# Set-up phase of a raw-semaphore hyperbolic block plus LSTM: the layer-norm statistics ring, PSUM placement and timing of the conditioning matmuls, and reuse of the q/k/v linear buffers

A Trainium2 kernel in raw Bass, reviewed for correctness before it was run.

## The reference

~~~python
import numpy as np
import jax
import jax.numpy as jnp
def _softmax(x, axis=-1):
    return jax.nn.softmax(x, axis=axis)
def _gelu(x):
    return jax.nn.gelu(x, approximate=True)
def _silu(x):
    return jax.nn.silu(x)
def _sigmoid(x):
    return jax.nn.sigmoid(x)
def _layernorm(x, axis=-1, eps=1e-05):
    m = jnp.mean(x, axis=axis, keepdims=True)
    v = jnp.var(x, axis=axis, keepdims=True)
    return (x - m) / jnp.sqrt(v + eps)
def _scatter_add(tgt, idx, src, axis=0):
    return tgt.at[idx].add(src)
def _segment_sum(src, seg, n):
    return jax.ops.segment_sum(src, seg, n)
kernel_name = 'mk_cond_resid_d2_seqx_r4_fb6a28'
def setup_inputs(seed: int=0):
    np.random.seed(seed)
    _w = jnp.asarray
    def _rec_inputs():
        import jax
        import jax.numpy as jnp
        _rk = jax.random.key(seed)
        x = -5.13e-06 + 0.01765 * jax.random.normal(jax.random.fold_in(_rk, 1), (4, 512, 256), jnp.float32)
        _lenS = 512 - jax.random.randint(jax.random.fold_in(_rk, 7), (4,), 0, max(1, 512 // 4) + 1, jnp.int32)
        _lenS2 = 512 - jax.random.randint(jax.random.fold_in(_rk, 8), (4,), 0, max(1, 512 // 4) + 1, jnp.int32)
        cond_1024 = 0.0061147 + 1.02565 * jax.random.normal(jax.random.fold_in(_rk, 11), (4, 256), jnp.float32)
        return (x, cond_1024)
    x, cond_1024 = _rec_inputs()
    def _L0_cond_setup():
        import math
        import jax, jax.numpy as jnp
        import numpy as np
        EPS = 1e-07
        MAX_TANH_ARG = 1.0 - 1e-05
        def _norm(x):
            return jnp.sqrt(jnp.sum(x * x, axis=-1, keepdims=True)).clip(EPS)
        def logmap0(x):
            n = _norm(x)
            return jnp.arctanh(jnp.clip(n, EPS, MAX_TANH_ARG)) * x / n
        def expmap0(v):
            n = _norm(v)
            return jnp.tanh(n) * v / n
        def mobius_add(x, y):
            x2 = jnp.sum(x * x, -1, keepdims=True)
            y2 = jnp.sum(y * y, -1, keepdims=True)
            xy = jnp.sum(x * y, -1, keepdims=True)
            num = (1 + 2 * xy + y2) * x + (1 - x2) * y
            den = (1 + 2 * xy + x2 * y2).clip(EPS)
            return num / den
        def plin(x, w, b):
            return expmap0(logmap0(x) @ w + b)
        def layer_norm(x, eps=1e-06):
            m = x.mean(-1, keepdims=True)
            v = ((x - m) ** 2).mean(-1, keepdims=True)
            return (x - m) / jnp.sqrt(v + eps)
        def _beta(a, b):
            return math.exp(math.lgamma(a) + math.lgamma(b) - math.lgamma(a + b))
        D, H, FF = (256, 16, 1024)
        HD = D // H
        BETA_N = _beta(D / 2, 0.5)
        BETA_H = _beta(HD / 2, 0.5)
        def _to_heads(p):
            B, S, _ = p.shape
            t = logmap0(p).reshape(B, S, H, HD) * (BETA_H / BETA_N)
            return expmap0(jnp.transpose(t, (0, 2, 1, 3)))
        def _from_heads(ph):
            B, _, S, _ = ph.shape
            t = logmap0(ph) * (BETA_N / BETA_H)
            t = jnp.transpose(t, (0, 2, 1, 3)).reshape(B, S, D)
            return expmap0(t)
        key = jax.random.key(seed)
        ks = jax.random.split(key, 20)
        B, S = (4, 256)
        x = expmap0(0.02 * jax.random.normal(ks[0], (B, S, D), jnp.float32))
        t_emb = jax.random.normal(ks[1], (B, 1, D), jnp.float32)
        g = lambda k, sh: 0.02 * jax.random.normal(k, sh, jnp.float32)
        return {'x': x, 't_emb': t_emb, 'w_q': g(ks[2], (D, D)), 'b_q': jnp.zeros((D,), jnp.float32), 'w_k': g(ks[3], (D, D)), 'b_k': jnp.zeros((D,), jnp.float32), 'w_v': g(ks[4], (D, D)), 'b_v': jnp.zeros((D,), jnp.float32), 'w_o': g(ks[5], (D, D)), 'b_o': jnp.zeros((D,), jnp.float32), 'w_f1': g(ks[6], (D, FF)), 'b_f1': jnp.zeros((FF,), jnp.float32), 'w_f2': g(ks[7], (FF, D)), 'b_f2': jnp.zeros((D,), jnp.float32), 'w_ada': g(ks[8], (D, 6 * D)), 'b_ada': jnp.zeros((6 * D,), jnp.float32)}
    _L0_cond_all = _L0_cond_setup()
    _L0_cond_in = {k: v for k, v in _L0_cond_all.items() if k in ('w_q', 'b_q', 'w_k', 'b_k', 'w_v', 'b_v', 'w_o', 'b_o', 'w_f1', 'b_f1', 'w_f2', 'b_f2', 'w_ada', 'b_ada')}
    del _L0_cond_all
    def _L1_cond_setup():
        import jax, jax.numpy as jnp
        import numpy as np
        D = 256
        H = 256
        N = 64
        T = 128
        def _lstm(x, h0, Wx, Wh, b):
            xW = jnp.einsum('ntd,dk->tnk', x, Wx) + b
            c0 = jnp.zeros_like(h0)
            Hdim = h0.shape[1]
            def step(carry, xw_t):
                prev_h, prev_c = carry
                a = xw_t + prev_h @ Wh
                i = jax.nn.sigmoid(a[:, 0:Hdim])
                f = jax.nn.sigmoid(a[:, Hdim:2 * Hdim])
                o = jax.nn.sigmoid(a[:, 2 * Hdim:3 * Hdim])
                g = jnp.tanh(a[:, 3 * Hdim:4 * Hdim])
                next_c = f * prev_c + i * g
                next_h = o * jnp.tanh(next_c)
                return ((next_h, next_c), next_h)
            _, hs = jax.lax.scan(step, (h0, c0), xW)
            return jnp.transpose(hs, (1, 0, 2))
        key = jax.random.key(seed)
        k1, k2, k3, k4 = jax.random.split(key, 4)
        x = jax.random.normal(k1, (N, T, D), dtype=jnp.float32)
        h0 = jax.random.normal(k2, (N, H), dtype=jnp.float32)
        Wx = jax.random.normal(k3, (D, 4 * H), dtype=jnp.float32) / np.sqrt(D)
        Wh = jax.random.normal(k4, (H, 4 * H), dtype=jnp.float32) / np.sqrt(H)
        b = jnp.zeros((4 * H,), dtype=jnp.float32)
        return {'x': x, 'h0': h0, 'Wx': Wx, 'Wh': Wh, 'b': b}
    _L1_cond_all = _L1_cond_setup()
    _L1_cond_in = {k: v for k, v in _L1_cond_all.items() if k in ('Wx', 'Wh', 'b')}
    del _L1_cond_all
    return {'x': x, 'cond_1024': cond_1024, 'L0_cond_w_q': _L0_cond_in['w_q'], 'L0_cond_b_q': _L0_cond_in['b_q'], 'L0_cond_w_k': _L0_cond_in['w_k'], 'L0_cond_b_k': _L0_cond_in['b_k'], 'L0_cond_w_v': _L0_cond_in['w_v'], 'L0_cond_b_v': _L0_cond_in['b_v'], 'L0_cond_w_o': _L0_cond_in['w_o'], 'L0_cond_b_o': _L0_cond_in['b_o'], 'L0_cond_w_f1': _L0_cond_in['w_f1'], 'L0_cond_b_f1': _L0_cond_in['b_f1'], 'L0_cond_w_f2': _L0_cond_in['w_f2'], 'L0_cond_b_f2': _L0_cond_in['b_f2'], 'L0_cond_w_ada': _L0_cond_in['w_ada'], 'L0_cond_b_ada': _L0_cond_in['b_ada'], 'L1_cond_Wx': _L1_cond_in['Wx'], 'L1_cond_Wh': _L1_cond_in['Wh'], 'L1_cond_b': _L1_cond_in['b']}
def reference(x, cond_1024, L0_cond_w_q, L0_cond_b_q, L0_cond_w_k, L0_cond_b_k, L0_cond_w_v, L0_cond_b_v, L0_cond_w_o, L0_cond_b_o, L0_cond_w_f1, L0_cond_b_f1, L0_cond_w_f2, L0_cond_b_f2, L0_cond_w_ada, L0_cond_b_ada, L1_cond_Wx, L1_cond_Wh, L1_cond_b):
    import jax
    import jax.numpy as jnp
    def _L0_cond_ref(x, t_emb, w_q, b_q, w_k, b_k, w_v, b_v, w_o, b_o, w_f1, b_f1, w_f2, b_f2, w_ada, b_ada):
        import math
        import jax, jax.numpy as jnp
        import numpy as np
        EPS = 1e-07
        MAX_TANH_ARG = 1.0 - 1e-05
        def _norm(x):
            return jnp.sqrt(jnp.sum(x * x, axis=-1, keepdims=True)).clip(EPS)
        def logmap0(x):
            n = _norm(x)
            return jnp.arctanh(jnp.clip(n, EPS, MAX_TANH_ARG)) * x / n
        def expmap0(v):
            n = _norm(v)
            return jnp.tanh(n) * v / n
        def mobius_add(x, y):
            x2 = jnp.sum(x * x, -1, keepdims=True)
            y2 = jnp.sum(y * y, -1, keepdims=True)
            xy = jnp.sum(x * y, -1, keepdims=True)
            num = (1 + 2 * xy + y2) * x + (1 - x2) * y
            den = (1 + 2 * xy + x2 * y2).clip(EPS)
            return num / den
        def plin(x, w, b):
            return expmap0(logmap0(x) @ w + b)
        def layer_norm(x, eps=1e-06):
            m = x.mean(-1, keepdims=True)
            v = ((x - m) ** 2).mean(-1, keepdims=True)
            return (x - m) / jnp.sqrt(v + eps)
        def _beta(a, b):
            return math.exp(math.lgamma(a) + math.lgamma(b) - math.lgamma(a + b))
        D, H, FF = (256, 16, 1024)
        HD = D // H
        BETA_N = _beta(D / 2, 0.5)
        BETA_H = _beta(HD / 2, 0.5)
        def _to_heads(p):
            B, S, _ = p.shape
            t = logmap0(p).reshape(B, S, H, HD) * (BETA_H / BETA_N)
            return expmap0(jnp.transpose(t, (0, 2, 1, 3)))
        def _from_heads(ph):
            B, _, S, _ = ph.shape
            t = logmap0(ph) * (BETA_N / BETA_H)
            t = jnp.transpose(t, (0, 2, 1, 3)).reshape(B, S, D)
            return expmap0(t)
        ada = t_emb @ w_ada + b_ada
        sh_msa, sc_msa, g_msa, sh_mlp, sc_mlp, g_mlp = jnp.split(ada, 6, axis=-1)
        residual = x
        xn = layer_norm(logmap0(x))
        xm = expmap0(xn * (1 + sc_msa) + sh_msa)
        q = _to_heads(plin(xm, w_q, b_q))
        k = _to_heads(plin(xm, w_k, b_k))
        v = _to_heads(plin(xm, w_v, b_v))
        qt, kt, vt = (logmap0(q), logmap0(k), logmap0(v))
        scores = jnp.einsum('bhqd,bhkd->bhqk', qt, kt) / math.sqrt(HD)
        attn = jax.nn.softmax(scores, axis=-1)
        out_h = expmap0(jnp.einsum('bhqk,bhkd->bhqd', attn, vt))
        attn_out = plin(_from_heads(out_h), w_o, b_o)
        attn_t = g_msa * logmap0(attn_out)
        x = mobius_add(residual, expmap0(attn_t))
        residual = x
        xn = layer_norm(logmap0(x))
        xm = expmap0(xn * (1 + sc_mlp) + sh_mlp)
        ff = plin(plin(xm, w_f1, b_f1), w_f2, b_f2)
        ff_t = g_mlp * logmap0(ff)
        return mobius_add(residual, expmap0(ff_t))
    def _L1_cond_ref(x, h0, Wx, Wh, b):
        import jax, jax.numpy as jnp
        import numpy as np
        D = 256
        H = 256
        N = 64
        T = 128
        def _lstm(x, h0, Wx, Wh, b):
            xW = jnp.einsum('ntd,dk->tnk', x, Wx) + b
            c0 = jnp.zeros_like(h0)
            Hdim = h0.shape[1]
            def step(carry, xw_t):
                prev_h, prev_c = carry
                a = xw_t + prev_h @ Wh
                i = jax.nn.sigmoid(a[:, 0:Hdim])
                f = jax.nn.sigmoid(a[:, Hdim:2 * Hdim])
                o = jax.nn.sigmoid(a[:, 2 * Hdim:3 * Hdim])
                g = jnp.tanh(a[:, 3 * Hdim:4 * Hdim])
                next_c = f * prev_c + i * g
                next_h = o * jnp.tanh(next_c)
                return ((next_h, next_c), next_h)
            _, hs = jax.lax.scan(step, (h0, c0), xW)
            return jnp.transpose(hs, (1, 0, 2))
        return _lstm(x, h0, Wx, Wh, b)
    x = x + _L0_cond_ref(x, cond_1024[:, None, :], L0_cond_w_q, L0_cond_b_q, L0_cond_w_k, L0_cond_b_k, L0_cond_w_v, L0_cond_b_v, L0_cond_w_o, L0_cond_b_o, L0_cond_w_f1, L0_cond_b_f1, L0_cond_w_f2, L0_cond_b_f2, L0_cond_w_ada, L0_cond_b_ada)
    x = x + _L1_cond_ref(x, cond_1024, L1_cond_Wx, L1_cond_Wh, L1_cond_b)
    return x
_drawn_inputs = setup_inputs
def setup_inputs(seed=0):
    import zlib
    import numpy as np
    out = dict(_drawn_inputs(seed))
    spreads = {'L0_cond_b_q': (0.0, 2.0),
     'L0_cond_b_k': (0.0, 2.0),
     'L0_cond_b_v': (0.0, 0.1),
     'L0_cond_b_o': (0.0, 0.1),
     'L0_cond_b_f1': (0.0, 0.1),
     'L0_cond_b_f2': (0.0, 0.1),
     'L0_cond_b_ada': (0.0, 0.1),
     'L1_cond_b': (0.0, 0.1)}
    factors = {'L0_cond_w_q': 127.65, 'L0_cond_w_k': 37.548}
    for name, (base, spread) in spreads.items():
        noise = np.random.default_rng([zlib.crc32(name.encode()), seed]).standard_normal(out[name].shape)
        drawn = base * np.exp(spread * noise) if base else spread * noise
        out[name] = jnp.asarray(drawn.astype(out[name].dtype))
    for name, factor in factors.items():
        out[name] = (out[name] * factor).astype(out[name].dtype)
    return out
~~~

## The kernel before

This version failed with a data race:

~~~text
RaceCondition: Single-core race (core 0)
WRITE(mv6) without proper synchronization with prior op READ(mv6) which is DVE instruction #11, but this WRITE is only synchronized with DVE instructions through #10.
Prior Instruction I-37282 : DVE BNStatsAggregate out=[dt.float32@mv_set:[[32, 128], [1, 2]]] in=[dt.float32@mv6_set:[[12, 128], [1, 6]]] 
Current Instruction I-37284 : DVE BNStats wait:S[s_vchain]>=2 out=[dt.float32@mv6_set:[[12, 128], [1, 6]]] in=[dt.float32@arena_set+512:[[4096, 128], [1, 256]]]  update:S[s_vchain]++1
~~~

Parts that the change does not touch are left out, as marked.

~~~python
import math
from contextlib import ExitStack
import numpy as np
import concourse.bass as bass
from concourse import mybir
F32 = mybir.dt.float32
F16 = mybir.dt.float16
I32 = mybir.dt.int32
ALU = mybir.AluOpType
ACT = mybir.ActivationFunctionType
AX = mybir.AxisListType
B, T, D, H, FF, P = 4, 512, 256, 16, 1024, 128
HD = D // H
KD = D // P
KF = FF // P
NB = T // P
NT = B * NB
HP = H // 2
GC = 4 * D // P
EPS, LN_EPS = 1e-7, 1e-6
MAX_TANH = float(np.float32(1.0 - 1e-5))
REACH = float(np.arctanh(np.float64(MAX_TANH)))
def _beta(a, b):
    return math.exp(math.lgamma(a) + math.lgamma(b) - math.lgamma(a + b))
HEAD = _beta(HD / 2, 0.5) / _beta(D / 2, 0.5)
TINY = 1e-30
QK_UP = 256.0
V_UP = 4096.0
H_UP = 2.0 ** 14
SERIES_BELOW = 0.01
# ... lines 31 to 45 left out
NUMBERS = 800
FIRST = -147
PAUSE = 65
ROW_TILE = 64
SETTLE = 13
HEADS = B * NB * H
RING = 32
ROUND = 16
# ... lines 54 to 56 left out
GATES_AT = (57, 58, 59, 60, 61, 62, 63, 63)
BESIDE, RAISE, HEADS_END = 2750, 4500, 300
# ... lines 59 to 64 left out
HEAD_AT = {head_slot(n): n for n in range(HEADS)}
PM_READ = {"merged": ("m_oc", 1), "rows": ("n_v", 1), "norm": ("n_nfc", 1), "gates": ("n_xc", GC), "out": ("o_s", 1)}
PM_ORDER = [use for slot, rank, use in sorted(
    [(merged_slot(k) + SETTLE, 0, ("merged", k)) for k in range(NT)] +
    [(RING * n - PAUSE + 1, 2, ("rows", n)) for n in range(NT)] +
    [(RING * n - PAUSE + 38, 1, ("norm", n)) for n in range(NT)] +
    [(RING * n - PAUSE + 57, 1, ("gates", n)) for n in range(NT)] +
# ... lines 72 to 85 left out
def bass_hyperbolic_block_then_lstm(nc, x, cond, w_q, b_q, w_k, b_k, w_v, b_v, w_o, b_o, w_f1, b_f1, w_f2, b_f2,
                                    w_ada, b_ada, w_x, w_h, b_l, out):
    ctx = ExitStack()
    with ctx:
        def sb(name, shape, dt=F32):
            return ctx.enter_context(nc.sbuf_tensor(name, shape, dt))
        def sem(name):
            return ctx.enter_context(nc.semaphore(name))
# ... lines 94 to 100 left out
        bf2 = sb("bf2", [P, D])
        blc = sb("blc", [P, GC])
        blc2 = sb("blc2", [P, GC])
        badac = sb("badac", [P, 6 * KD])
        ident = sb("ident", [P, P])
        ident16 = sb("ident16", [P, P], F16)
        ones = sb("ones", [P, P])
        adac = sb("adac", [P, 2 * KD, B])
        rows = sb("rows", [P, 4, D])
        cst = sb("cst", [P, 3, NT])
        big1 = sb("big1", [P, 8])
        sc = sb("sc", [P, NUMBERS])
        unit = sb("unit", [P, GC])
        h0c = sb("h0c", [P, GC, B])
        kap = sb("kap", [P, NT])
        kmn = sb("kmn", [P, NT])
        mv6 = sb("mv6", [P, 2, 6])
        mv = sb("mv", [P, NT, 2])
        mv1 = sb("mv1", [P, 2])
        nfrow = sb("nfrow", [1, P])
        c0T = sb("c0T", [P, KD, B])
        qTs = sb("qTs", [P, NT, HP, P], F16)
        kT = sb("kT", [P, B, HP, T], F16)
        vs = sb("vs", [P, B, NB, H, 2 * HD + 1], F16)
        oT = sb("oT", [P, 2, KD, NB, B, RING])
        xr = sb("xr", [P, 3, D])
        X = sb("X", [P, 3, D])
        hs = sb("hs", [P, 2, KD, B, RING])
        weights = sb("weights", [P, 4, 2, T], F16)
        w32 = sb("w32", [P, 4, T])
        zeros = sb("zeros", [P, D], F16)
        uo = sb("uo", [P, 2, D])
        osq = sb("osq", [P, D])
        oS = sb("oS", [P, D])
        wada = qTs[:, 10:16].rearrange("p n h t -> p (n h t)").bitcast(F32).rearrange("p (k n) -> p k n", k=KD)
        arena = sb("arena", [P, NT * D])
        xin = arena[:].rearrange("p (t d) -> p t d", d=D)
        xw = arena[:, 0:2 * RING * GC * B].rearrange("p (g b t) -> p g b t", g=GC, b=B)
        fT = arena[:, 2048:3072].rearrange("p (c t) -> p c t", c=KF)
        fsq = arena[:, 3072:4096].rearrange("p (c t) -> p c t", c=KF)
# ... lines 141 to 147 left out
        XT = XTf.rearrange("p (k t) -> p k t", k=KD)
# ... lines 149 to 151 left out
        usq = sb("usq", [P, KD, P])
        wh = oT[:, :, :, :, :, :].rearrange("p a k w b t -> p (a k w b t)").rearrange("p (k n) -> p k n", k=KD)
        v32 = osq[:].rearrange("p (h e) -> p h e", h=H)
        early = w32[:, :, :].rearrange("p a t -> p (a t)")
        c0R = early[:, 0:256].rearrange("p (k b t) -> p k b t", k=KD, b=B)
        lin_odd = early[:, 512:1280].rearrange("p (a d) -> p a d", a=3)
        stack = sb("stack", [P, H, 2, 2 * HD], F16)
# ... lines 159 to 172 left out
        psum = ctx.enter_context(nc.psum_tensor("psum", [P, 8, 512], F32))
# ... lines 174 to 197 left out
        HALF_DOWN, HALF_UP, DOWN = 0, 1, 2
# ... lines 199 to 201 left out
        def clip(ch, dst, nsq, w, a, b, done=None):
            g = nc.gpsimd
            ch.link(g.tensor_scalar(a, nsq, TINY, None, ALU.max))
            power(ch, b, a, HALF_DOWN, w)
            last = g.tensor_scalar(dst, b, REACH, 1.0, ALU.mult, ALU.min)
# ... lines 207 to 210 left out
        def row_ratio(ch, n):
# ... lines 212 to 215 left out
            power(ch, one("ta"), nsq, HALF_UP, 1)
            ch.send(g.tensor_scalar(one("nd1"), one("ta"), EPS, None, ALU.max))
            ch.link(g.tensor_scalar(one("nc1"), one("ta"), EPS, MAX_TANH, ALU.max, ALU.min))
            ch.link(g.tensor_scalar(one("tb"), one("nc1"), -1.0, 1.0, ALU.mult, ALU.add))
            power(ch, one("tc"), one("tb"), DOWN, 1)
# ... lines 221 to 232 left out
        def row_scale(ch, done):
            g = nc.gpsimd
            ch.send(g.tensor_scalar(one("la"), one("lE"), -2.0, one("z2"), ALU.mult, ALU.add))
            ch.link(g.tensor_tensor(one("lb"), one("z1"), one("lE"), ALU.add))
            power(ch, one("lc"), one("lb"), DOWN, 1)
            ch.link(g.tensor_scalar(one("L1"), one("la"), one("lc"), one("ly"), ALU.mult, ALU.add))
            ch.link(g.tensor_scalar(one("lam"), one("L1"), one("ndi"), 0.5, ALU.mult, ALU.mult))
            ch.link(g.tensor_tensor(one("ta"), one("ser"), one("lam"), ALU.subtract))
            ch.link(g.tensor_scalar(one("lamf"), one("ta"), one("small"), one("lam"), ALU.mult, ALU.add))
            ch.link(g.tensor_tensor(one("tb"), one("lamf"), one("lamf"), ALU.mult))
            ch.link(g.tensor_scalar(one("tc"), one("tb"), one("varn"), LN_EPS, ALU.mult, ALU.add))
            power(ch, one("ta"), one("tc"), HALF_DOWN, 1)
            g.tensor_tensor(one("kapn"), one("lamf"), one("ta"), ALU.mult).then_inc(done, 1)
        CHUNK = (0, 1, 6, 7, 2, 3, 4, 5)
        UNIT = (0.5,) * 2 + (1.0,) * 2 + (0.5,) * 4
        GROUP_ROWS = (bank[2][:, D:2 * D], bank[3][:, D:2 * D], bank[6][:, 0:D], bank[6][:, D:2 * D])
        GATE_BANKS = ((pA, 0, 4), (pF, 4, 2), (pO, 6, 2))
        def gate_cols(which, r):
            bk, g0, n = GATE_BANKS[which]
            return bk[:, r * n * B * 2:(r + 1) * n * B * 2].rearrange("p (c e) -> p c e", e=2)
        WLOADS = 6
        def lin_of(k):
            return (lin_even, lin_odd)[k % 2]
        FIRST_TILES, LAST_TILES = (0, B), (B, NT)
        W1 = 2 * HD + 1
        def x_of(n):
            return xr[:, n % 3, :]
        def X_of(n):
            return X[:, n % 3, :]
        block = ctx.enter_context(nc.Block())
        @block.sync
        def _(sp):
            sp.dma_start(c0, cond).then_inc(s["ld_c"], 16)
            for j in range(NB):
                sp.dma_start(xin[:, B * j:B * (j + 1), :], x[:, j * P:(j + 1) * P, :].rearrange("b p d -> p b d")).then_inc(s[f"ld_x{j}"], 16)
            for i, w in enumerate((w_q, w_k, w_v)):
                sp.dma_start(wqkv[:, :, i, :], w.rearrange("(k p) n -> p k n", p=P)).then_inc(s["ld_q"], 16)
# ... lines 270 to 290 left out
        def _(pool):
# ... lines 292 to 309 left out
            def values(k):
# ... lines 311 to 313 left out
                g.tensor_tensor(v32, lin_of(k)[:, 2, :].rearrange("p (h e) -> p h e", e=HD),
                                num("fv", H).unsqueeze(2).to_broadcast([P, H, HD]), ALU.mult).then_inc(s["p_v"], 1)
                hold(pool, "p_v", k + 1)
                g.tensor_copy(vh, v32).then_inc(s["p_vh"], 1)
# ... lines 318 to 334 left out
            def merged(k, r):
                F = lambda name: num(name, 2 * H)[:, k % 2 * H:(k % 2 + 1) * H]
# ... lines 337 to 358 left out
            def mobius_arg(ch, p, done):
                N = lambda name: one(name + p)
# ... lines 361 to 366 left out
            def mobius_factors(ch, p, nsq_x, done):
                N = lambda name: one(name + p)
# ... lines 369 to 431 left out
        def _(pe):
# ... lines 433 to 439 left out
            for c in range(2 * KD):
                for kc in range(KD):
                    last = mm(bank[1][:, c * B:(c + 1) * B], wada[:, kc, c * P:(c + 1) * P], c0T[:, kc, :],
                              start=kc == 0, stop=kc == KD - 1)
            last.then_inc(s["adap"], 1)
            def x_turned(k):
# ... lines 446 to 448 left out
                for c in range(KD):
                    last = tr(bank[0][:, c * P:(c + 1) * P], xn[:, c * P:(c + 1) * P], ident[:])
                last.then_inc(s["p_xT"], 1)
            def row_norm(k):
# ... lines 453 to 455 left out
                for c in range(KD):
                    last = mm(bank[1][:, 0:1], usq[:, c, :], ones[:, 0:1], start=c == 0, stop=c == KD - 1)
                last.then_inc(s["p_n"], 1)
            def linears(k):
# ... lines 460 to 464 left out
                for i in range(3):
                    for kc in range(KD):
                        last = mm(bank[2 + i][:, 0:D], uT[:, k % 2, kc, :], wqkv[:, kc, i, :], start=kc == 0, stop=kc == KD - 1,
                                  skip_group_check=True)
                last.then_inc(s["p_mm"], 1)
# ... lines 470 to 476 left out
                last.then_inc(s["p_kT"], 1)
                pe.wait_ge(s["p_hq"], k + 1)
                if k >= 1:
                    pe.wait_ge(s["p_qc"], k)
                for hp in range(HP):
                    last = tr(half_words(7)[:, hp * P:(hp + 1) * P],
                              qstack[:, 2 * hp:2 * hp + 2, :, :].rearrange("p h a e -> p (h a e)"), ident16[:])
                last.then_inc(s["p_qT"], 1)
            def between_turns(turn):
                if turn == 0:
                    pe.wait_ge(s["pk"], 1)
                    tr(bank[6][0:1, 0:P], big1[:, 2:3], ident[:]).then_inc(s["wmax"], 1)
                if turn == 1:
                    pe.wait_ge(s["pk"], 2)
                    mm(bank[6][:, 256:257], ones[0:1, :], big1[0:1, 4:5], start=True, stop=True, skip_group_check=True).then_inc(s["wmax"], 1)
                if 3 <= turn < 7:
                    i, part = turn - 3, (2, 5, 4, 3)[turn - 3]
                    if i == 0:
                        pe.wait_ge(s["unit_s"], 1)
                    for kc in range(KD):
                        last = mm(GROUP_ROWS[i], c0R[:, kc, :, :].rearrange("p b t -> p (b t)"), wada[:, kc, part * D:(part + 1) * D],
                                  start=kc == 0, stop=kc == KD - 1, skip_group_check=True)
                    last.then_inc(s["gp"], 1)
                if 7 <= turn < 11:
                    if turn == 7:
                        pe.wait_ge(s["ld_h"], 16)
                    for gi in (2 * (turn - 7), 2 * (turn - 7) + 1):
                        c = CHUNK[gi]
                        for kc in range(KD):
                            last = mm(bank[4][:, D + gi * B:D + (gi + 1) * B], wh[:, kc, c * P:(c + 1) * P], c0T[:, kc, :],
                                      start=kc == 0, stop=kc == KD - 1, skip_group_check=True)
                    last.then_inc(s["h0p"], 1)
            for turn in range(-3, NT + 2):
                if 0 <= turn - 2:
                    heads_turned(turn - 2)
                if 0 <= turn + 1 < NT:
                    linears(turn + 1)
                if turn + 3 < NT:
                    x_turned(turn + 3)
                if 0 <= turn + 2 < NT:
                    row_norm(turn + 2)
                between_turns(turn)
            pe.wait_ge(s["ld_w"], 16 * WLOADS)
            pe.wait_ge(s["gp_s"], 2)
            pe.wait_ge(s["h0_s"], 1)
            pe.wait_ge(s["p_kc"], NT)
            pe.wait_ge(s["p_qc"], NT)
            pe.wait_ge(s["p_vl"], NT)
            pe.wait_ge(s["l_init"], 1)
            def scores(m):
                k, h = m // H, m % H
                j, b, hp, half = k // B, k % B, h // 2, h % 2
                part = slice(64 * half, 64 * half + 64)
                if m >= 2:
                    pe.wait_ge(s["t_e"], m - 1)
                for kc in range(NB):
                    last = mm(bank[m % 2][:, kc * P:(kc + 1) * P], kT[part, b, hp, kc * P:(kc + 1) * P],
                              qTs[part, k, hp, :], start=True, stop=True, skip_group_check=True)
                last.then_inc(s["t_S"], 1)
            def weighted(m):
# ... lines 537 to 540 left out
                for kc in range(NB):
                    for wl in range(2):
                        last = mm(pV[:, h % 8 * W1:(h % 8 + 1) * W1], weights[:, m % 4, wl, kc * P:(kc + 1) * P], vs[:, k % B, kc, h, :],
                                  start=kc == 0 and wl == 0, stop=kc == NB - 1 and wl == 1, skip_group_check=True)
                last.then_inc(s["t_AV"], 1)
# ... lines 546 to 550 left out
            def wait_pM(use, n):
                before = PM_ORDER.index((use, n)) - 1
                if before >= 0:
                    kind, i = PM_ORDER[before]
                    read, each = PM_READ[kind]
                    pe.wait_ge(s[read], each * (i + 1))
# ... lines 557 to 563 left out
            def post(n, r):
                if r in (1, 2):
                    kc = r - 1
                    if kc == 0:
                        pe.wait_ge(s["m_oc"], B * (n // B + 1))
                        wait_pM("rows", n)
                    last = mm(pM[:, 0:D], oT[:, n // B % 2, kc, n % B, :, :].rearrange("p b t -> p (b t)"), wo[:, kc, :], start=kc == 0, stop=kc == KD - 1,
                              skip_group_check=True)
# ... lines 572 to 605 left out
                if r == 42:
                    pe.wait_ge(s["n_nfr"], n + 1)
                    mm(pM[:, D:D + 1], nfrow[0:1, :], ones[0:1, 0:1], start=True, stop=True, skip_group_check=True).then_inc(s["n_nft"], 1)
                if r == 56:
                    pe.wait_ge(s["n_X"], n + 1)
# ... lines 611 to 613 left out
                for gi in range(GC):
                    if r == GATES_AT[gi]:
# ... lines 616 to 618 left out
                        elif GATES_AT[gi - 1] < r:
                            pe.wait_ge(s["n_xc"], GC * n + gi)
                        c = CHUNK[gi]
                        for kc in range(KD):
# ... lines 623 to 625 left out
            def put_round(i):
                n = i // RING
                pe.wait_ge(s["n_xc"], GC * n + GC)
                if i == 0:
                    pe.wait_ge(s["l_x0"], 1)
                    pe.wait_ge(s["w_lo"], GC)
                at_ = i % (2 * RING)
                for (bk, g0, w), read in zip(GATE_BANKS, ("l_gA", "l_gF", "l_gO")):
# ... lines 634 to 682 left out
        def _(act):
            A = nc.scalar.activation
            act.dma_start(wada, w_ada.rearrange("(k p) n -> p k n", p=P)).then_inc(s["ld_c"], 16)
            act.dma_start(badac[:], b_ada.rearrange("(c p) -> p c", p=P), allow_slow_non_contiguous=True).then_inc(s["ld_c"], 16)
            for i, bias in enumerate((b_q, b_k, b_v)):
                act.dma_start(bqkv[:, i, :], bias.partition_broadcast(P)).then_inc(s["ld_bq"], 16)
            act.dma_start(wh, w_h.rearrange("(k p) n -> p k n", p=P)).then_inc(s["ld_h"], 16)
            act.dma_start(bo[:], b_o.partition_broadcast(P)).then_inc(s["ld_b"], 16)
            act.dma_start(bf2[:], b_f2.partition_broadcast(P)).then_inc(s["ld_b"], 16)
            for i, part in enumerate((2, 5, 4, 3)):
                act.dma_start(rows[:, i, :], b_ada[part * D:(part + 1) * D].partition_broadcast(P)).then_inc(s["ld_b"], 16)
            nc.scalar.preload_act_table_set("natural_log_exp_and_others")
            def logs(tiles, number):
# ... lines 696 to 698 left out
            def normed(k):
                if k >= 1:
                    act.wait_ge(s["p_xT"], k)
                if k == 0 or k == B:
                    act.wait_ge(s["ln1"], 1 + k // B)
                A(xn[:], xin[:, k, :], ACT.Identity, scale=kap[:, k:k + 1], bias=kmn[:, k:k + 1]).then_inc(s["p_xn"], 1)
            def modulated(k):
                b = k % B
# ... lines 707 to 730 left out
            def heads_kept(k):
# ... lines 732 to 734 left out
                if k == 10:
                    act.wait_ge(s["gp"], 4)
                A(qTs[:, k, :, :].rearrange("p h t -> p (h t)"), half_words(7)[:, 0:HP * P], ACT.Copy).then_inc(s["p_qc"], 1)
            def high_half(gi):
                c = CHUNK[gi]
                if gi == 0:
                    act.wait_ge(s["unit_s"], 1)
                A(wh16[:, 0, :, gi * P:(gi + 1) * P], wh[:, :, c * P:(c + 1) * P], ACT.Copy,
                  scale=big1[:, 6:7] if UNIT[gi] == 1.0 else big1[:, 5:6]).then_inc(s["w_hi"], 1)
            logs(FIRST_TILES, 1)
            normed(0)
# ... lines 746 to 765 left out
            def attention(t):
                if t - 1 in HEAD_AT:
                    m = HEAD_AT[t - 1]
                    if m >= 4:
                        act.wait_ge(s["t_AV"], m - 3)
                    A(weights[:, m % 4, 0, :], bank[m % 2], ACT.Exp, scale=1.0 / (math.sqrt(HD) * QK_UP * QK_UP)).then_inc(s["t_e"], 1)
                if t in HEAD_AT:
                    m = HEAD_AT[t]
                    act.wait_ge(s["t_S"], m + 1)
                    if m >= 4:
                        act.wait_ge(s["t_l"], 2 * m - 6)
                    A(w32[:, m % 4, :], bank[m % 2], ACT.Exp, scale=1.0 / (math.sqrt(HD) * QK_UP * QK_UP)).then_inc(s["t_E"], 1)
            def merged(k, r):
                if r == 1:
# ... lines 780 to 783 left out
                if r == SETTLE:
                    act.wait_ge(s["m_oT"], k + 1)
                    j, b = k // B, k % B
                    if k == 0:
                        act.wait_ge(s["w_lo"], GC)
                    if j >= 2:
                        act.wait_ge(s["n_wo"], B * (j - 1))
                    A(oT[:, j % 2, :, :, b, :], pM[:, 0:D].rearrange("p (c w t) -> p c w t", c=KD, t=RING), ACT.Copy).then_inc(s["m_oc"], 1)
            def post(n, r):
# ... lines 793 to 852 left out
                if r == 56:
                    act.wait_ge(s["n_XT"], n + 1)
                    A(XTf, pP[:, 0:D], ACT.Copy).then_inc(s["n_Xc"], 1)
                for gi in range(GC):
                    if r == GATES_AT[gi]:
                        act.wait_ge(s["n_g"], GC * n + gi + 1 + GATES_AT[gi + 1:].count(r))
                        A(xw[:, gi, :, n % 2 * RING:(n % 2 + 1) * RING], pM[:, gi % 4 * P:(gi % 4 + 1) * P].rearrange("p (b t) -> p b t", b=B),
                          ACT.Identity, scale=unit[:, gi:gi + 1], bias=blc2[:, gi:gi + 1]).then_inc(s["n_xc"], 1)
            def step(i):
                m = i + 1
# ... lines 863 to 875 left out
        def _(v):
# ... lines 877 to 881 left out
            d.memset(hl[:, 0, :, :, 0], -1.0).then_inc(s["dinit"], 1)
            d.memset(zeros[:], 0.0).then_inc(s["dinit"], 1)
            v.sem_inc(s["l_lo"], 1)
            d.memset(cmul[:, :, 0], 0.0).then_inc(s["dinit"], 1)
            d.memset(cmul[:, :, 2], 0.5).then_inc(s["dinit"], 1)
            d.memset(cadd[:], 0.0).then_inc(s["dinit"], 1)
            v.wait_ge(s["dinit"], 7)
            nv = 0
            def link(ins):
                nonlocal nv
                nv += 1
                ins.then_inc(s["vchain"], 1)
                v.wait_ge(s["vchain"], nv)
            def statistics(first, last):
                nonlocal nv
                for k in range(first, last):
                    if k % B == 0:
                        v.wait_ge(s[f"ld_x{k // B}"], 16)
                    d.bn_stats(mv6[:, k % 2, :], xin[:, k, :]).then_inc(s["vchain"], 1)
                    nv += 1
                    if k > first:
                        d.bn_aggr(mv[:, k - 1, :], mv6[:, (k - 1) % 2, :])
                    v.wait_ge(s["vchain"], nv)
                link(d.bn_aggr(mv[:, last - 1, :], mv6[:, (last - 1) % 2, :]))
            def norms(tiles, part):
                lo, hi = tiles
                w, number = hi - lo, (FIRST_TILES, LAST_TILES).index(tiles)
                m, var = mv[:, lo:hi, 0], mv[:, lo:hi, 1]
                N = lambda name: num(f"k{name}{lo}", w)
                if part == 1:
                    link(d.tensor_tensor(N("a"), m, m, ALU.mult))
                    link(d.tensor_tensor(N("c"), N("a"), var, ALU.add))
                    d.tensor_scalar(N("b"), N("c"), float(D), None, ALU.mult).then_inc(s["q_in"], 1)
                if part == 2:
                    v.wait_ge(s["q_out"], 2 * number + 1)
                    link(d.tensor_scalar(N("nd"), N("a"), EPS, None, ALU.max))
                    link(d.tensor_scalar(N("nc"), N("nd"), MAX_TANH, None, ALU.min))
                    link(d.tensor_scalar(N("c"), N("nc"), -1.0, 1.0, ALU.mult, ALU.add))
                    link(d.reciprocal(N("d"), N("c")))
# ... lines 921 to 926 left out
                    link(d.tensor_scalar(N("small"), N("n2"), SERIES_BELOW, None, ALU.is_lt))
                if part == 3:
                    v.wait_ge(s["lnr"], number + 1)
                    link(d.scalar_tensor_tensor(N("lam"), N("L"), 0.5, N("ndi"), ALU.mult, ALU.mult))
# ... lines 931 to 935 left out
                    d.tensor_scalar(N("b"), N("d"), LN_EPS, None, ALU.add).then_inc(s["q_in"], 1)
                if part == 4:
                    v.wait_ge(s["q_out"], 2 * number + 2)
                    link(d.tensor_tensor(kap[:, lo:hi], N("lamf"), N("a"), ALU.mult))
# ... lines 940 to 943 left out
            v.wait_ge(s["c0t"], 1)
            d.tensor_copy(c0T[:], bank[0][:, 0:KD * B].rearrange("p (k b) -> p k b", b=B)).then_inc(s["c0t_s"], 1)
            norms(FIRST_TILES, 2)
            statistics(6, 8)
            v.wait_ge(s["c0t_s"], 1)
            d.tensor_copy(c0R, c0T[:].unsqueeze(3).to_broadcast([P, KD, B, RING])).then_inc(s["c0t_s"], 1)
            norms(FIRST_TILES, 3)
            statistics(8, 11)
# ... lines 952 to 954 left out
            v.wait_ge(s["adap"], 1)
            link(d.tensor_tensor(adac[:], bank[1][:, 0:2 * KD * B].rearrange("p (c b) -> p c b", b=B),
                                 badac[:, 0:2 * KD].unsqueeze(2).to_broadcast([P, 2 * KD, B]), ALU.add))
            d.tensor_scalar(adac[:, KD:2 * KD, :], adac[:, KD:2 * KD, :], 1.0, None, ALU.add).then_inc(s["ada_s"], 1)
            norms(LAST_TILES, 2)
            v.wait_ge(s["ld_h"], 16)
            d.tensor_reduce(big1[:, 0:1], wh, axis=AX.XY, op=ALU.max)
            norms(LAST_TILES, 3)
            link(d.tensor_reduce(big1[:, 1:2], wh, axis=AX.XY, op=ALU.min))
            link(d.tensor_scalar(big1[:, 3:4], big1[:, 1:2], -1.0, 2.0 ** -60, ALU.mult, ALU.max))
            d.tensor_tensor(big1[:, 2:3], big1[:, 0:1], big1[:, 3:4], ALU.max).then_inc(s["pk"], 1)
            def linears(k):
                v.wait_ge(s["p_mm"], k + 1)
                v.wait_ge(s["p_su"], k + 1)
                if k == 0:
                    v.wait_ge(s["ld_bq"], 16 * 3)
                d.scalar_tensor_tensor(lin_of(k), psum[:, 2:5, 0:D], num("su"), bqkv, ALU.mult, ALU.add).then_inc(s["p_lin"], 1)
            def row_norm(k):
                v.wait_ge(s["p_n"], k + 1)
                if k >= 1:
                    v.wait_ge(s["p_su"], k)
                d.tensor_copy(num("nu"), bank[1][:, 0:1]).then_inc(s["p_ns"], 1)
            def factors(k):
                v.wait_ge(s["p_r"], k + 1)
                link(d.tensor_scalar(num("ct", 3), num("rss", 51)[:, 48:51], REACH * HEAD, HEAD, ALU.mult, ALU.min))
                if k >= 1:
                    v.wait_ge(s["p_v"], k)
                by_three = lambda t: t.rearrange("p (a h) -> p a h", a=3)
                d.scalar_tensor_tensor(by_three(num("f", 48)), by_three(num("rss", 51)[:, 0:48]), REACH,
                                       num("ct", 3).unsqueeze(2).to_broadcast([P, 3, H]), ALU.mult, ALU.min).then_inc(s["p_f"], 1)
                v.wait_ge(s["p_f"], k + 1)
                by_head = lambda t: t.rearrange("p a (h e) -> p (a h) e", e=HD)
                d.scalar_tensor_tensor(by_head(qk), by_head(lin_of(k)[:, 0:2, :]), QK_UP,
                                       num("f", 48)[:, 0:2 * H].unsqueeze(2).to_broadcast([P, 2 * H, HD]), ALU.mult, ALU.mult).then_inc(s["p_qk"], 1)
            def head_sums(k):
                v.wait_ge(s["p_sq"], k + 1)
# ... lines 991 to 994 left out
                link(d.tensor_reduce(num("ss", 51)[:, 48:51], num("ss", 51)[:, 0:48].rearrange("p (a h) -> p a h", a=3), axis=AX.X, op=ALU.add))
                d.tensor_scalar(num("ss", 51), num("ss", 51), 1.0, None, ALU.max).then_inc(s["p_ss"], 1)
            def halves(k):
                q3, k3 = (qk[:, i, :].rearrange("p (h e) -> p h e", e=HD) for i in range(2))
# ... lines 999 to 1014 left out
            def between_turns(turn):
                if turn == -1:
                    norms(LAST_TILES, 4)
                if turn == 0:
                    v.wait_ge(s["wmax"], 1)
                    link(d.tensor_reduce(big1[0:1, 5:6], bank[6][0:1, 0:P], axis=AX.X, op=ALU.max))
                    d.tensor_scalar(big1[0:1, 4:5].bitcast(I32), big1[0:1, 5:6].bitcast(I32), 0x7F800000, None, ALU.bitwise_and).then_inc(s["pk"], 1)
                if turn == 2:
                    v.wait_ge(s["wmax"], 2)
                    link(d.tensor_copy(big1[:, 6:7], bank[6][:, 256:257]))
                    link(d.reciprocal(big1[:, 7:8], big1[:, 6:7]))
                    for g0 in range(GC):
                        d.tensor_scalar(unit[:, g0:g0 + 1], big1[:, 7:8], H_UP * 2.0 ** 14 * UNIT[g0], None, ALU.mult)
                    link(d.tensor_scalar(big1[:, 0:1], big1[:, 6:7], 1.0 / (H_UP * 2.0 ** 14), None, ALU.mult))
                    d.tensor_scalar(big1[:, 5:6], big1[:, 7:8], 2.0 ** 13, None, ALU.mult)
                    d.tensor_scalar(big1[:, 6:7], big1[:, 7:8], 2.0 ** 14, None, ALU.mult).then_inc(s["unit_s"], 1)
            for turn in range(-1, NT + 1):
                if 0 <= turn < NT:
                    linears(turn)
                if turn + 1 < NT:
                    row_norm(turn + 1)
                if 0 <= turn - 1:
                    factors(turn - 1)
                if 0 <= turn < NT:
                    head_sums(turn)
                if 0 <= turn - 1:
                    halves(turn - 1)
                between_turns(turn)
            v.wait_ge(s["gp"], 4)
            v.wait_ge(s["ld_b"], 16 * 6)
            for i in range(4):
                last = d.tensor_tensor(rows[:, i, :], GROUP_ROWS[i], rows[:, i, :], ALU.add)
            last.then_inc(s["gp_s"], 1)
            v.wait_ge(s["h0p"], 4)
            v.wait_ge(s["unit_s"], 1)
            d.tensor_tensor(h0c[:], bank[4][:, D:D + GC * B].rearrange("p (g b) -> p g b", b=B), unit[:].unsqueeze(2).to_broadcast([P, GC, B]), ALU.mult)
            v.wait_ge(s["ld_w"], 16 * WLOADS)
            d.tensor_tensor(blc2[:, 0:2], blc[:, 0:2], unit[:, 0:2], ALU.mult)
            d.tensor_tensor(blc2[:, 2:4], blc[:, 6:8], unit[:, 2:4], ALU.mult)
            d.tensor_tensor(blc2[:, 4:8], blc[:, 2:6], unit[:, 4:8], ALU.mult).then_inc(s["h0_s"], 1)
            v.wait_ge(s["gp_s"], 1)
            d.tensor_scalar(rows[:, 2, :], rows[:, 2, :], 1.0, None, ALU.add).then_inc(s["gp_s"], 1)
            v.wait_ge(s["w_hi"], GC)
            for gi, c in enumerate(CHUNK):
                d.scalar_tensor_tensor(wh16[:, 1, :, gi * P:(gi + 1) * P], wh[:, :, c * P:(c + 1) * P],
                                       big1[:, 6:7] if UNIT[gi] == 1.0 else big1[:, 5:6], wh16[:, 0, :, gi * P:(gi + 1) * P],
                                       ALU.mult, ALU.subtract).then_inc(s["w_lo"], 1)
            def low_weights(m, half):
                part = slice(half * T // 2, (half + 1) * T // 2)
                v.wait_ge(s["t_e"], m + 1)
                d.tensor_tensor(weights[:, m % 4, 1, part], w32[:, m % 4, part], weights[:, m % 4, 0, part], ALU.subtract).then_inc(s["t_l"], 1)
            def attention(t):
                for half in (1, 0):
                    if t - 2 - half in HEAD_AT:
                        low_weights(HEAD_AT[t - 2 - half], half)
                m = HEAD_AT.get(t - 5, 0)
# ... lines 1071 to 1093 left out
            def merged_ahead(k, r):
                F = lambda name: num(name, 2 * H)[:, k % 2 * H:(k % 2 + 1) * H]
                if r == 3:
# ... lines 1097 to 1100 left out
                    d.tensor_scalar(num("smn", H), num("ssn", H), REACH * REACH, None, ALU.min).then_inc(s["m_mn"], 1)
                    ask_for(("heads", k), d.tensor_scalar(num("smx", H), num("ssn", H), 1.0, None, ALU.max))
                if r == 5:
                    v.wait_ge(s["m_now"], k + 1)
# ... lines 1105 to 1133 left out
            def rows_arg(p, done):
                N = lambda name: one(name + p)
# ... lines 1136 to 1139 left out
            def rows_factors(p, nsq_x, done):
                N = lambda name: one(name + p)
# ... lines 1142 to 1210 left out
            def post(n, r):
# ... lines 1212 to 1218 left out
                if r == 3:
                    v.wait_ge(s["n_v"], n + 1)
                    if n >= 1:
                        v.wait_ge(s["n_n2"], n)
                    d.tensor_tensor(gaA, vA, rows[:, 0, :], ALU.mult).then_inc(s["n_ga"], 1)
                if r == 4:
                    v.wait_ge(s[f"ld_r{n % 3}"], 16 * B * (n // 3 + 1))
# ... lines 1226 to 1233 left out
                if r == 11:
                    v.wait_ge(s["n_x2"], n + 1)
                    d.bn_stats(mv6[:, 0, :], X_of(n)).then_inc(s["n_s6"], 1)
                    v.wait_ge(s["n_s6"], n + 1)
                    d.bn_aggr(mv1[:], mv6[:, 0, :]).then_inc(s["n_st"], 1)
                if r == 14:
                    v.wait_ge(s["n_z"], n + 1)
                    d.tensor_copy(one("zi"), one("z1").bitcast(I32)).then_inc(s["n_zi"], 1)
                if r == 20:
                    v.wait_ge(s["n_km"], n + 1)
                    if n >= 1:
                        v.wait_ge(s["n_uT"], n)
                    d.scalar_tensor_tensor(un, X_of(n), one("negm"), rows[:, 2, :], ALU.add, ALU.mult).then_inc(s["n_u0"], 1)
                if r == 21:
                    v.wait_ge(s["n_u0"], n + 1)
                    d.scalar_tensor_tensor(un, un, one("kapn"), rows[:, 3, :], ALU.mult, ALU.add).then_inc(s["n_un"], 1)
                if r == 41:
                    v.wait_ge(s["n_nf"], n + 1)
# ... lines 1252 to 1261 left out
                if r == 45:
                    v.wait_ge(s["n_a2"], n + 1)
                    d.tensor_tensor(gaB, a2, rows[:, 1, :], ALU.mult).then_inc(s["n_ga2"], 1)
                if r == 46:
                    v.wait_ge(s["n_ga2"], n + 1)
# ... lines 1267 to 1277 left out
            def step(i):
# ... lines 1279 to 1298 left out
                d.tensor_tensor_scan(lo3, ot3[:].rearrange("p c e -> p (c e)"), hi3, 0.0, ALU.mult, ALU.subtract).then_inc(s["l_lo"], 1)
                d.tensor_copy(cadd[:, :, 0:2], cnew[:, :, 2:3].to_broadcast([P, KD * B, 2])).then_inc(s["l_cc"], 1)
                n = i // RING
                d.tensor_tensor(hs[:, n % 2, :, :, i % RING], by_k(oU), by_k(tC), ALU.mult).then_inc(s["l_hs"], 1)
# ... lines 1303 to 1309 left out
            for t in range(FIRST, T):
                if t == 0:
                    v.wait_ge(s["n_xc"], GC)
                    v.wait_ge(s["h0_s"], 1)
                    d.tensor_tensor(xw[:, :, :, 0], xw[:, :, :, 0], h0c[:], ALU.add).then_inc(s["l_x0"], 1)
                if t >= 0:
                    step(t)
                pieces(t, attention, merged, post, out_rows)
            out_rows(NT - 1)
_INS = ["x", "cond_1024"] + [f"L0_cond_{n}" for n in ("w_q", "b_q", "w_k", "b_k", "w_v", "b_v", "w_o", "b_o", "w_f1", "b_f1",
                                                        "w_f2", "b_f2", "w_ada", "b_ada")] + ["L1_cond_Wx", "L1_cond_Wh", "L1_cond_b"]
def kernel(**inputs):
# ... lines 1322 to 1327 left out
    for name in _INS:
        a = _np.ascontiguousarray(inputs[name])
        arrays[f"in_{name}_dram"] = a
        args.append(nc.dram_tensor(f"in_{name}_dram", a.shape, _mybir.dt.from_np(a.dtype), kind="ExternalInput").ap())
    args.append(nc.dram_tensor("out_0_dram", (B, T, D), _mybir.dt.float32, kind="ExternalOutput").ap())
# ... lines 1333 to 1336 left out
~~~

## The change

The change orders the set-up phase without giving up its overlap. `bn_stats` and `bn_aggr` run over a three-slot `mv6` ring in which every instruction increments `vchain`, so each reuse and each read waits for exactly the instruction it needs. The conditioning-row and initial-state matmuls leave the banks that the linears use and take turns in bank 6, with `gp`, `gp_s` and `h0p` handing the bank between TensorE and VectorE. VectorE also waits for the value product on GpSimd before it refills a `lin_of` buffer.

~~~diff
--- before.py
+++ after.py
@@ -113,9 +113,9 @@
         unit = sb("unit", [P, GC])
         h0c = sb("h0c", [P, GC, B])
         kap = sb("kap", [P, NT])
         kmn = sb("kmn", [P, NT])
-        mv6 = sb("mv6", [P, 2, 6])
+        mv6 = sb("mv6", [P, 3, 6])
         mv = sb("mv", [P, NT, 2])
         mv1 = sb("mv1", [P, 2])
         nfrow = sb("nfrow", [1, P])
         c0T = sb("c0T", [P, KD, B])
@@ -244,9 +244,9 @@
             power(ch, one("ta"), one("tc"), HALF_DOWN, 1)
             g.tensor_tensor(one("kapn"), one("lamf"), one("ta"), ALU.mult).then_inc(done, 1)
         CHUNK = (0, 1, 6, 7, 2, 3, 4, 5)
         UNIT = (0.5,) * 2 + (1.0,) * 2 + (0.5,) * 4
-        GROUP_ROWS = (bank[2][:, D:2 * D], bank[3][:, D:2 * D], bank[6][:, 0:D], bank[6][:, D:2 * D])
+        GROUP_ROWS = (bank[6][:, 0:D], bank[6][:, D:2 * D])
         GATE_BANKS = ((pA, 0, 4), (pF, 4, 2), (pO, 6, 2))
         def gate_cols(which, r):
             bk, g0, n = GATE_BANKS[which]
             return bk[:, r * n * B * 2:(r + 1) * n * B * 2].rearrange("p (c e) -> p c e", e=2)
@@ -488,23 +488,27 @@
                     tr(bank[6][0:1, 0:P], big1[:, 2:3], ident[:]).then_inc(s["wmax"], 1)
                 if turn == 1:
                     pe.wait_ge(s["pk"], 2)
                     mm(bank[6][:, 256:257], ones[0:1, :], big1[0:1, 4:5], start=True, stop=True, skip_group_check=True).then_inc(s["wmax"], 1)
-                if 3 <= turn < 7:
-                    i, part = turn - 3, (2, 5, 4, 3)[turn - 3]
+                if turn in (3, 4, 6, 7):
+                    i = (3, 4, 6, 7).index(turn)
+                    part = (2, 5, 4, 3)[i]
                     if i == 0:
                         pe.wait_ge(s["unit_s"], 1)
+                    if i == 2:
+                        pe.wait_ge(s["gp_s"], 1)
                     for kc in range(KD):
-                        last = mm(GROUP_ROWS[i], c0R[:, kc, :, :].rearrange("p b t -> p (b t)"), wada[:, kc, part * D:(part + 1) * D],
+                        last = mm(GROUP_ROWS[i % 2], c0R[:, kc, :, :].rearrange("p b t -> p (b t)"), wada[:, kc, part * D:(part + 1) * D],
                                   start=kc == 0, stop=kc == KD - 1, skip_group_check=True)
                     last.then_inc(s["gp"], 1)
-                if 7 <= turn < 11:
-                    if turn == 7:
+                if 9 <= turn < 13:
+                    if turn == 9:
                         pe.wait_ge(s["ld_h"], 16)
-                    for gi in (2 * (turn - 7), 2 * (turn - 7) + 1):
+                        pe.wait_ge(s["gp_s"], 2)
+                    for gi in (2 * (turn - 9), 2 * (turn - 9) + 1):
                         c = CHUNK[gi]
                         for kc in range(KD):
-                            last = mm(bank[4][:, D + gi * B:D + (gi + 1) * B], wh[:, kc, c * P:(c + 1) * P], c0T[:, kc, :],
+                            last = mm(bank[6][:, gi * B:(gi + 1) * B], wh[:, kc, c * P:(c + 1) * P], c0T[:, kc, :],
                                       start=kc == 0, stop=kc == KD - 1, skip_group_check=True)
                     last.then_inc(s["h0p"], 1)
             for turn in range(-3, NT + 2):
                 if 0 <= turn - 2:
@@ -516,9 +520,8 @@
                 if 0 <= turn + 2 < NT:
                     row_norm(turn + 2)
                 between_turns(turn)
             pe.wait_ge(s["ld_w"], 16 * WLOADS)
-            pe.wait_ge(s["gp_s"], 2)
             pe.wait_ge(s["h0_s"], 1)
             pe.wait_ge(s["p_kc"], NT)
             pe.wait_ge(s["p_qc"], NT)
             pe.wait_ge(s["p_vl"], NT)
@@ -893,17 +896,22 @@
                 ins.then_inc(s["vchain"], 1)
                 v.wait_ge(s["vchain"], nv)
             def statistics(first, last):
                 nonlocal nv
-                for k in range(first, last):
-                    if k % B == 0:
-                        v.wait_ge(s[f"ld_x{k // B}"], 16)
-                    d.bn_stats(mv6[:, k % 2, :], xin[:, k, :]).then_inc(s["vchain"], 1)
-                    nv += 1
+                before = nv
+                for k in range(first, last + 1):
+                    if k < last:
+                        if k % B == 0:
+                            v.wait_ge(s[f"ld_x{k // B}"], 16)
+                        if k >= first + 3:
+                            v.wait_ge(s["vchain"], before + 2 * (k - first) - 3)
+                        d.bn_stats(mv6[:, k % 3, :], xin[:, k, :]).then_inc(s["vchain"], 1)
+                        nv += 1
                     if k > first:
-                        d.bn_aggr(mv[:, k - 1, :], mv6[:, (k - 1) % 2, :])
-                    v.wait_ge(s["vchain"], nv)
-                link(d.bn_aggr(mv[:, last - 1, :], mv6[:, (last - 1) % 2, :]))
+                        v.wait_ge(s["vchain"], before + max(1, 2 * (k - first) - 2))
+                        d.bn_aggr(mv[:, k - 1, :], mv6[:, (k - 1) % 3, :]).then_inc(s["vchain"], 1)
+                        nv += 1
+                v.wait_ge(s["vchain"], nv)
             def norms(tiles, part):
                 lo, hi = tiles
                 w, number = hi - lo, (FIRST_TILES, LAST_TILES).index(tiles)
                 m, var = mv[:, lo:hi, 0], mv[:, lo:hi, 1]
@@ -967,8 +975,10 @@
                 v.wait_ge(s["p_mm"], k + 1)
                 v.wait_ge(s["p_su"], k + 1)
                 if k == 0:
                     v.wait_ge(s["ld_bq"], 16 * 3)
+                if k >= 2:
+                    v.wait_ge(s["p_v"], k - 1)
                 d.scalar_tensor_tensor(lin_of(k), psum[:, 2:5, 0:D], num("su"), bqkv, ALU.mult, ALU.add).then_inc(s["p_lin"], 1)
             def row_norm(k):
                 v.wait_ge(s["p_n"], k + 1)
                 if k >= 1:
@@ -1027,8 +1037,14 @@
                         d.tensor_scalar(unit[:, g0:g0 + 1], big1[:, 7:8], H_UP * 2.0 ** 14 * UNIT[g0], None, ALU.mult)
                     link(d.tensor_scalar(big1[:, 0:1], big1[:, 6:7], 1.0 / (H_UP * 2.0 ** 14), None, ALU.mult))
                     d.tensor_scalar(big1[:, 5:6], big1[:, 7:8], 2.0 ** 13, None, ALU.mult)
                     d.tensor_scalar(big1[:, 6:7], big1[:, 7:8], 2.0 ** 14, None, ALU.mult).then_inc(s["unit_s"], 1)
+                if turn in (5, 8):
+                    i = 2 * (turn // 8)
+                    v.wait_ge(s["gp"], i + 2)
+                    v.wait_ge(s["ld_b"], 16 * 6)
+                    d.tensor_tensor(rows[:, i, :], GROUP_ROWS[0], rows[:, i, :], ALU.add)
+                    d.tensor_tensor(rows[:, i + 1, :], GROUP_ROWS[1], rows[:, i + 1, :], ALU.add).then_inc(s["gp_s"], 1)
             for turn in range(-1, NT + 1):
                 if 0 <= turn < NT:
                     linears(turn)
                 if turn + 1 < NT:
@@ -1039,21 +1055,16 @@
                     head_sums(turn)
                 if 0 <= turn - 1:
                     halves(turn - 1)
                 between_turns(turn)
-            v.wait_ge(s["gp"], 4)
-            v.wait_ge(s["ld_b"], 16 * 6)
-            for i in range(4):
-                last = d.tensor_tensor(rows[:, i, :], GROUP_ROWS[i], rows[:, i, :], ALU.add)
-            last.then_inc(s["gp_s"], 1)
             v.wait_ge(s["h0p"], 4)
             v.wait_ge(s["unit_s"], 1)
-            d.tensor_tensor(h0c[:], bank[4][:, D:D + GC * B].rearrange("p (g b) -> p g b", b=B), unit[:].unsqueeze(2).to_broadcast([P, GC, B]), ALU.mult)
+            d.tensor_tensor(h0c[:], bank[6][:, 0:GC * B].rearrange("p (g b) -> p g b", b=B), unit[:].unsqueeze(2).to_broadcast([P, GC, B]), ALU.mult)
             v.wait_ge(s["ld_w"], 16 * WLOADS)
             d.tensor_tensor(blc2[:, 0:2], blc[:, 0:2], unit[:, 0:2], ALU.mult)
             d.tensor_tensor(blc2[:, 2:4], blc[:, 6:8], unit[:, 2:4], ALU.mult)
             d.tensor_tensor(blc2[:, 4:8], blc[:, 2:6], unit[:, 4:8], ALU.mult).then_inc(s["h0_s"], 1)
-            v.wait_ge(s["gp_s"], 1)
+            v.wait_ge(s["gp_s"], 2)
             d.tensor_scalar(rows[:, 2, :], rows[:, 2, :], 1.0, None, ALU.add).then_inc(s["gp_s"], 1)
             v.wait_ge(s["w_hi"], GC)
             for gi, c in enumerate(CHUNK):
                 d.scalar_tensor_tensor(wh16[:, 1, :, gi * P:(gi + 1) * P], wh[:, :, c * P:(c + 1) * P],
~~~

## The check

The check is the build for the chip, then a run in the instruction-level simulator with its race detector on. The run must end, and the outputs must be finite and agree with the reference within bounds. The ways it can end:

A. it passes
B. a data race: two accesses to the same memory (SBUF, PSUM or DRAM) that nothing orders, a PSUM bank conflict among them
C. a semaphore race: a wait that different increments can meet, or an increment or clear that is not ordered with a wait and can change what the wait sees
D. deadlock or hang: instructions wait on each other for ever, whether the build finds the cycle, the simulator stops, or the run times out
E. NaN or inf turns up in an output or on the way
F. wrong values: finite, but they differ from the reference by more than the check allows
G. a read of memory that was never written or still holds another tile's data, or an access out of bounds
H. the build refuses the kernel: no space, an operand or instruction that the hardware rules do not allow, or a check of the builder such as low-precision accumulation
I. the chip stops the program with an error

## The review, before the run

**Statistics ring.** Write j = k − first and n = last − first.
- `bn_stats` j is increment 1 for j = 0 and 2j after that. `bn_aggr` j is increment 2j+3, except the last, which is 2n.
- Slot reuse at j ≥ 3 needs `bn_aggr` j−3, which is increment 2j−3. The code waits for `before + 2 * (k - first) - 3`, an exact match.
- The read of tile j−1 needs increment 2j−2, or 1 at j = 1. The code waits for `max(1, 2 * (k - first) - 2)`, also exact.
- With n = 4 the order is s0, s1, a0, s2, a1, s3, a2, a3. s3 waits for 3, which is a0; a2 waits for 4, which is s2; a3 waits for 6, which is s3.
- The closing wait covers 2n, so the next call and `norms` start clean. The reported write-after-read on `mv6` is closed.
- The later `mv6[:, 0, :]` in `post` is ordered by `n_s6` and then by later self-waits such as `n_u0`.

**Bank 6, in time order.**
- The two `wmax` results are read by VectorE at turns 0 and 2. `unit_s` follows both reads, and PE waits for it before group 0 at turn 3.
- Groups 0 and 1 (turns 3 and 4) bring `gp` to 2, and VectorE reads at turn 5 after `gp` ≥ 2.
- PE overwrites at turn 6 only after `gp_s` ≥ 1, which sits on the second of the two adds.
- Groups 2 and 3 bring `gp` to 4, and VectorE reads at turn 8. PE writes the initial state at turn 9 after `gp_s` ≥ 2.
- Turns 9 to 12 give four `h0p` increments, and VectorE waits for 4.
- The main phase waits for `h0_s`, which VectorE raises after reading bank 6 and after all its turns. Dropping the old PE wait on `gp_s` is therefore covered.
- No accumulation group is left open when another `start` clears the bank's bits, so the PSUM page's zero-region rule is kept.

**Deadlock over these waits.** PE `linears(7)` at turn 6 refills banks that VectorE `linears(6)` must have emptied, so VectorE is already past turn 5. The same reasoning holds at turn 9. For their `gp` waits, VectorE turns 5 and 8 need only PE turns 4 and 7. ACT's `gp` ≥ 4 before `heads_kept(10)` overwrites `wada` is met at PE turn 7, well before `heads_turned(10)` at turn 12.

**Row mapping.** Parts (2, 5, 4, 3) go to rows 0 to 3. `2 * (turn // 8)` gives 0 and 2. The `+ 1.0` on row 2 waits for `gp_s` ≥ 2. Later row reads follow VectorE self-waits.

**`lin_of` reuse.**
- The late reader of tile k−2 on another engine is GpSimd `values(k-2)`, which raises `p_v` to k−1. The new wait is exactly that.
- VectorE's own read in `factors(k-2)` is covered by the `link` in `head_sums(k-1)`. The squares are covered by `p_sq`.
- The wait now comes before `row_norm(k+1)`. It would hang only if GpSimd ran `values(k-2)` after the row scale of tile k+1. The GpSimd loop is not shown, but with `values(t-1)` in turn t it is safe. `factors` already waits for `p_v` in the same turn.

**Other lifetimes.** `c0R` and `lin_odd` share `w32`, which ACT overwrites only after PE has waited for `h0_s` and `p_vl`. `wh` lives in `oT`, which ACT overwrites only after PE output that follows the h0 matmuls. The `big1` columns are separated by `link`. `rows` is loaded before use by `ld_b` ≥ 96.

**Rules and numerics.** Each VectorE add or multiply on bank 6 has one PSUM input, and shapes are unchanged ([128, 256] and [128, 32]). The arithmetic is the same as before.

**Least trust.** The previous run stopped at the eleventh VectorE instruction, so everything later in this schedule has no evidence behind it. A leftover race in the hidden set-up or main-loop code is the main risk, followed by the hidden GpSimd order against the new `p_v` wait.

Chances: A 0.61, B 0.20, C 0.03, D 0.06, E 0.01, F 0.05, G 0.02, H 0.02, I 0.00.

Forecast: A

## The result

The version passed the check. It also gave the right result on a Trainium2 chip.

## Why

**Statistics ring.** The printed report shows what had to change in this ring. It names a `BNStats` write of `mv6` reading `arena_set+512`. At 256 columns a tile, that is tile 2. The unordered read is the `BNStatsAggregate` of slot 0.

In the old loop `bn_aggr` for k − 1 carried no increment inside the loop. The wait `S[s_vchain]>=2` was therefore met by the two `bn_stats` alone.

Now both instructions increment `vchain`. Counted from `before`, a four-tile call goes s0=1, s1=2, a0=3, s2=4, a1=5, s3=6, a2=7, a3=8.
- Slot 0 is written again at s3, which waits for `before + 2 * (k - first) - 3` = 3, exactly a0.
- a2 waits for 4, which is s2, and a3 waits for 6, which is s3.
- The last `v.wait_ge(s["vchain"], nv)` covers every aggregate, so the next call may use any slot.

Two small slips would reopen the race, by count (not run). A threshold one lower would let s3 run behind s1 only, with a0 uncovered. Keeping two slots with `% 2` and the same waits would let s2 write the slot that a0 is reading.

**Bank 6.** PE writes groups 0 and 1 at turns 3 and 4. VectorE reads them at turn 5 behind `v.wait_ge(s["gp"], i + 2)`, which is 2. PE writes the bank again at turn 6 behind `pe.wait_ge(s["gp_s"], 1)`. The second pair repeats this at turns 6 and 7, then 8. The h0 matmuls at turn 9 wait for `gp_s` 2.

The two adds share one increment on the second add; both run in order on VectorE. The first group waits for `unit_s`, which follows both `wmax` reads.

These waits close no cycle among themselves. VectorE's wait at turn 5 needs only PE turn 4, and the wait at turn 8 needs only PE turn 7; both stand earlier in PE's code than the `gp_s` wait they release. Had VectorE asked for `gp` 4 at turn 5, it would have stood before its first `gp_s` increment. PE would have stood before the third group, and both would have waited for ever (not run).

The old placement put groups 0 and 1 in the upper halves of banks 2 and 3 and the h0 outputs in that of bank 4; groups 2 and 3 were already in bank 6. `linears` reads `psum[:, 2:5, 0:D]` from those banks. The Trainium skill's PSUM page counts disjoint columns of one bank and quadrant as a collision, so the move removes that exposure.

**Row 2.** `gp_s` now rises twice before the `+ 1.0`, and the wait was raised from 1 to 2 to match. Left at 1, that wait would no longer cover the add made at turn 8; the `link` in `head_sums` at turn 9 waits for a later VectorE instruction and covers it all the same.

**`lin_of`.** When `linears(k)` starts, the last VectorE wait on `p_v` shown was in `factors(k-2)`, for k − 2. The product on GpSimd for tile k − 2 brings `p_v` to k − 1. The new `v.wait_ge(s["p_v"], k - 1)` names that product. The run ended, so it closes no cycle with the GpSimd loop.

**Not settled.** The earlier run stopped at `mv6`. No run shows whether the old bank layout or the old `lin_of` reuse would have been reported. A semaphore such as `p_su` may already have ordered the latter. No run shown here left out one edit alone.

## On a chip

Here the result states that the version also gave the right result on a Trainium2 chip; how many runs that covers is not shown.

## The review in hindsight

The forecast was right. The deciding step was the numbered order "s0, s1, a0, s2, a1, s3, a2, a3", set against both wait formulas. It showed that each wait names the instruction it needs, and that the final wait covers the whole call. The walk of bank 6 turn by turn did the same for the hand-over of that bank.

There is one misreading and one weak step. "The previous run stopped at the eleventh VectorE instruction" misreads the report: #11 is the earlier read, and the run stopped at the write after it.

The no-deadlock argument opened with what `linears(7)` must wait for, though that wait is not among the printed lines. Its later sentence, "VectorE turns 5 and 8 need only PE turns 4 and 7", is the firmer one: in PE's printed code each of those groups comes before the `gp_s` wait that the VectorE read releases.

The review also did not ask whether the old `factors` wait already covered the `lin_of` reuse. By count it reached only k − 2.

## What to carry to other kernels

When several instructions of one engine share a counting semaphore, number every increment, compare the wait before a refill with the number of the slot's last reader, and compare the wait before a read with the number of its writer. An instruction that carries no increment has no number of its own to wait for. The first of the two adds was covered by a later increment on the same in-order engine; in the old `mv6` loop no such wait stood before the refill. When matmul outputs move to a bank used in turns, check that each refill waits for the read of the previous contents, and check every wait on a semaphore whose increments changed against the new count.
